# Attention phase: softmax over the memory slots reworked across VectorE and ScalarE, with its semaphores and denominators

A Trainium2 kernel in raw Bass, reviewed for correctness before it was run.

## The reference

~~~python
import numpy as np
import jax
import jax.numpy as jnp
def _softmax(x, axis=-1):
    return jax.nn.softmax(x, axis=axis)
def _gelu(x):
    return jax.nn.gelu(x, approximate=True)
def _silu(x):
    return jax.nn.silu(x)
def _sigmoid(x):
    return jax.nn.sigmoid(x)
def _layernorm(x, axis=-1, eps=1e-05):
    m = jnp.mean(x, axis=axis, keepdims=True)
    v = jnp.var(x, axis=axis, keepdims=True)
    return (x - m) / jnp.sqrt(v + eps)
def _scatter_add(tgt, idx, src, axis=0):
    return tgt.at[idx].add(src)
def _segment_sum(src, seg, n):
    return jax.ops.segment_sum(src, seg, n)
kernel_name = 'mk_macaron_d1_jaxref_r4_27bbfe'
def setup_inputs(seed: int=0):
    np.random.seed(seed)
    _w = jnp.asarray
    def _L0_attn_setup():
        import jax, jax.numpy as jnp
        import numpy as np
        B, T, D = (1, 512, 512)
        H, DK, DV, M = (16, 64, 128, 64)
        KEY_DIM, VALUE_DIM = (H * DK, H * DV)
        EPS = 1e-05
        CLAMP_MIN, CLAMP_MAX = (-32.0, 32.0)
        XAVIER_GAIN = 2.0 ** (-2.5)
        def _chunk_abc(q, k, v, s):
            scale = q.shape[-1] ** (-0.5)
            z = jax.lax.cumlogsumexp(s, axis=2)
            g = jnp.exp(jnp.concatenate([z[:, :, :1], z[:, :, :-1]], axis=2) - z)
            p = jnp.exp(s - z)
            tfirst = lambda x: jnp.moveaxis(x, 2, 0)
            qT, kT, vT, pT, gT = map(tfirst, (q * scale, k, v, p, g))
            b, h = (q.shape[0], q.shape[1])
            hk0 = jnp.zeros((b, h, q.shape[-1], s.shape[-1]), q.dtype)
            def step_k(hk, x):
                q_t, k_t, p_t, g_t = x
                hk = hk * g_t[:, :, None, :] + k_t[..., None] * p_t[:, :, None, :]
                return (hk, jnp.einsum('bhk,bhkm->bhm', q_t, hk))
            _, okT = jax.lax.scan(step_k, hk0, (qT, kT, pT, gT))
            pvT = jax.nn.softmax(okT, axis=-1)
            hv0 = jnp.zeros((b, h, s.shape[-1], v.shape[-1]), q.dtype)
            def step_v(hv, x):
                pv_t, v_t, p_t, g_t = x
                hv = hv * g_t[..., None] + p_t[..., None] * v_t[:, :, None, :]
                return (hv, jnp.einsum('bhm,bhmv->bhv', pv_t, hv))
            _, ovT = jax.lax.scan(step_v, hv0, (pvT, vT, pT, gT))
            return jnp.moveaxis(ovT, 0, 2)
        key = jax.random.key(seed)
        ks = jax.random.split(key, 8)
        def w(k, fan_in, fan_out):
            std = XAVIER_GAIN * np.sqrt(2.0 / (fan_in + fan_out))
            return jax.random.normal(k, (fan_in, fan_out), jnp.float32) * std
        return {'hidden_states': jax.random.normal(ks[0], (B, T, D), jnp.float32), 'Wq': w(ks[1], D, KEY_DIM), 'Wk': w(ks[2], D, KEY_DIM), 'Wv': w(ks[3], D, VALUE_DIM), 'Wg': w(ks[4], D, VALUE_DIM), 'Ws': w(ks[5], D, H * M), 'Wo': w(ks[6], VALUE_DIM, D), 'g_norm_weight': jnp.ones((DV,), jnp.float32)}
    _L0_attn_in = _L0_attn_setup()
    def _L0_ffn_setup():
        import jax, jax.numpy as jnp
        import numpy as np
        DIM = 512
        HIDDEN = 2048
        NUM_EXPERTS = 2
        BATCH, SEQ = (4, 256)
        key = jax.random.key(seed)
        k1, k2, k3, k4 = jax.random.split(key, 4)
        x = jax.random.normal(k1, (BATCH, SEQ, DIM), dtype=jnp.float32)
        w_router = jax.random.normal(k2, (NUM_EXPERTS, DIM), dtype=jnp.float32) * (1.0 / np.sqrt(DIM))
        w_fc = jax.random.normal(k3, (NUM_EXPERTS, HIDDEN, DIM), dtype=jnp.float32) * (1.0 / np.sqrt(DIM))
        w_proj = jax.random.normal(k4, (NUM_EXPERTS, DIM, HIDDEN), dtype=jnp.float32) * (1.0 / np.sqrt(HIDDEN))
        return {'x': x, 'w_router': w_router, 'w_fc': w_fc, 'w_proj': w_proj}
    _L0_ffn_in = _L0_ffn_setup()
    _d = {'L0_attn_hidden_states': _L0_attn_in['hidden_states'], 'L0_attn_Wq': _L0_attn_in['Wq'], 'L0_attn_Wk': _L0_attn_in['Wk'], 'L0_attn_Wv': _L0_attn_in['Wv'], 'L0_attn_Wg': _L0_attn_in['Wg'], 'L0_attn_Ws': _L0_attn_in['Ws'], 'L0_attn_Wo': _L0_attn_in['Wo'], 'L0_attn_g_norm_weight': _L0_attn_in['g_norm_weight'], 'L0_ffn_w_router': _L0_ffn_in['w_router'], 'L0_ffn_w_fc': _L0_ffn_in['w_fc'], 'L0_ffn_w_proj': _L0_ffn_in['w_proj']}
    _x0 = _d['L0_attn_hidden_states']
    _d['L0_attn_hidden_states'] = jax.random.normal(jax.random.fold_in(jax.random.key(seed), 1), (2, 1024, 512), dtype=_x0.dtype)
    del _x0
    return _d
def reference(L0_attn_hidden_states, L0_attn_Wq, L0_attn_Wk, L0_attn_Wv, L0_attn_Wg, L0_attn_Ws, L0_attn_Wo, L0_attn_g_norm_weight, L0_ffn_w_router, L0_ffn_w_fc, L0_ffn_w_proj):
    def _L0_attn_ref(hidden_states, Wq, Wk, Wv, Wg, Ws, Wo, g_norm_weight):
        import jax, jax.numpy as jnp
        import numpy as np
        B, T, D = (1, 512, 512)
        H, DK, DV, M = (16, 64, 128, 64)
        KEY_DIM, VALUE_DIM = (H * DK, H * DV)
        EPS = 1e-05
        CLAMP_MIN, CLAMP_MAX = (-32.0, 32.0)
        XAVIER_GAIN = 2.0 ** (-2.5)
        def _chunk_abc(q, k, v, s):
            scale = q.shape[-1] ** (-0.5)
            z = jax.lax.cumlogsumexp(s, axis=2)
            g = jnp.exp(jnp.concatenate([z[:, :, :1], z[:, :, :-1]], axis=2) - z)
            p = jnp.exp(s - z)
            tfirst = lambda x: jnp.moveaxis(x, 2, 0)
            qT, kT, vT, pT, gT = map(tfirst, (q * scale, k, v, p, g))
            b, h = (q.shape[0], q.shape[1])
            hk0 = jnp.zeros((b, h, q.shape[-1], s.shape[-1]), q.dtype)
            def step_k(hk, x):
                q_t, k_t, p_t, g_t = x
                hk = hk * g_t[:, :, None, :] + k_t[..., None] * p_t[:, :, None, :]
                return (hk, jnp.einsum('bhk,bhkm->bhm', q_t, hk))
            _, okT = jax.lax.scan(step_k, hk0, (qT, kT, pT, gT))
            pvT = jax.nn.softmax(okT, axis=-1)
            hv0 = jnp.zeros((b, h, s.shape[-1], v.shape[-1]), q.dtype)
            def step_v(hv, x):
                pv_t, v_t, p_t, g_t = x
                hv = hv * g_t[..., None] + p_t[..., None] * v_t[:, :, None, :]
                return (hv, jnp.einsum('bhm,bhmv->bhv', pv_t, hv))
            _, ovT = jax.lax.scan(step_v, hv0, (pvT, vT, pT, gT))
            return jnp.moveaxis(ovT, 0, 2)
        b, t, _ = hidden_states.shape
        to_heads = lambda x, d: jnp.transpose(x.reshape(b, t, H, d), (0, 2, 1, 3))
        q = to_heads(hidden_states @ Wq, DK)
        k = to_heads(hidden_states @ Wk, DK)
        v = to_heads(hidden_states @ Wv, DV)
        s = jnp.clip(to_heads(hidden_states @ Ws, M), CLAMP_MIN, CLAMP_MAX)
        o = jnp.transpose(_chunk_abc(q, k, v, s), (0, 2, 1, 3))
        g = (hidden_states @ Wg).reshape(b, t, H, DV)
        o = o * jax.lax.rsqrt(jnp.mean(jnp.square(o), axis=-1, keepdims=True) + EPS) * g_norm_weight
        o = o * (g * jax.nn.sigmoid(g))
        return o.reshape(b, t, VALUE_DIM) @ Wo
    def _L0_ffn_ref(x, w_router, w_fc, w_proj):
        import jax, jax.numpy as jnp
        import numpy as np
        DIM = 512
        HIDDEN = 2048
        NUM_EXPERTS = 2
        BATCH, SEQ = (4, 256)
        bsz, seq, dim = x.shape
        num_experts = w_router.shape[0]
        x_flat = x.reshape(-1, dim)
        logits = x_flat @ w_router.T
        probs = jax.nn.softmax(logits, axis=-1)
        top_idx = jnp.argmax(probs, axis=-1)
        top_weight = jnp.take_along_axis(probs, top_idx[:, None], axis=1)[:, 0]
        h = jnp.einsum('nd,ehd->enh', x_flat, w_fc)
        a = jnp.square(jnp.where(h >= 0, h, 0.5 * h))
        expert_out = jnp.einsum('enh,edh->end', a, w_proj)
        mask = (top_idx[None, :] == jnp.arange(num_experts)[:, None]).astype(x.dtype)
        out = jnp.einsum('end,en->nd', expert_out, mask * top_weight[None, :])
        return out.reshape(bsz, seq, dim)
    x = L0_attn_hidden_states
    x = x + 0.5 * _L0_ffn_ref(_layernorm(x, axis=-1), L0_ffn_w_router, L0_ffn_w_fc, L0_ffn_w_proj)
    x = x + _L0_attn_ref(_layernorm(x, axis=-1), L0_attn_Wq, L0_attn_Wk, L0_attn_Wv, L0_attn_Wg, L0_attn_Ws, L0_attn_Wo, L0_attn_g_norm_weight)
    x = x + 0.5 * _L0_ffn_ref(_layernorm(x, axis=-1), L0_ffn_w_router, L0_ffn_w_fc, L0_ffn_w_proj)
    return x
_drawn_inputs = setup_inputs
def setup_inputs(seed=0):
    import zlib
    import numpy as np
    out = dict(_drawn_inputs(seed))
    spreads = {'L0_attn_g_norm_weight': (1.0, 0.6)}
    factors = {'L0_attn_Wq': 64.0,
     'L0_attn_Wk': 64.0,
     'L0_attn_Wv': 2.853,
     'L0_attn_Wg': 2.726,
     'L0_attn_Ws': 33.692}
    for name, (base, spread) in spreads.items():
        noise = np.random.default_rng([zlib.crc32(name.encode()), seed]).standard_normal(out[name].shape)
        drawn = base * np.exp(spread * noise) if base else spread * noise
        out[name] = jnp.asarray(drawn.astype(out[name].dtype))
    for name, factor in factors.items():
        out[name] = (out[name] * factor).astype(out[name].dtype)
    return out
~~~

## The kernel before

This version passed the check below.

Parts that the change does not touch are left out, as marked.

~~~python
from contextlib import ExitStack
import concourse.bass as bass
from concourse import mybir
F32 = mybir.dt.float32
F32R = mybir.dt.float32r
I32 = mybir.dt.int32
ALU = mybir.AluOpType
ACT = mybir.ActivationFunctionType
AX = mybir.AxisListType
P = 128
BATCH, SEQ, D = 2, 1024, 512
TOK = BATCH * SEQ
TILES = TOK // P
KC = D // P
EPS = 1e-5
EXPERTS, HIDDEN = 2, 2048
HT = HIDDEN // P
GROUP = 512
GROUPS = TOK // GROUP
SLOTS = GROUPS + 1
BLOCK = GROUP // 2
BLOCKS = TOK // BLOCK
GT = GROUP // P
RT = 4
RING = 4
GATHERS = 6
AHEAD = 2
assert HT % RING == 0 and HT == TILES and TILES == RT * GT
HEADS, DK, DV, M = 16, 64, 128, 64
PAIRS = HEADS // 2
CHUNK = P
UNIT = 512
UC = UNIT // CHUNK
UNITS = TOK // UNIT
HALVES = SEQ // UNIT
CLAMP = 32.0
QKS = KC * 3 * P
VG = KC * 4 * P
WO = 2 * D
PIECE = 1024
PIECES = [(0, QKS // 2), (QKS // 2, QKS // 2), (QKS, PIECE), (QKS + PIECE, PIECE), (QKS + VG, WO)]
def phase_constants(nc, top):
    c = {}
    c["ident"] = top.enter_context(nc.sbuf_tensor("ident", [P, P], F32))
    c["causal"] = top.enter_context(nc.sbuf_tensor("causal", [P, P], F32))
    c["ones"] = top.enter_context(nc.sbuf_tensor("ones", [P, P], F32))
    c["later"] = top.enter_context(nc.sbuf_tensor("later", [P, P], F32))
    c["minus_half"] = top.enter_context(nc.sbuf_tensor("minus_half", [P, TILES], F32))
    const_set = top.enter_context(nc.semaphore("const_set"))
    const_done = top.enter_context(nc.semaphore("const_done"))
# ... lines 51 to 78 left out
def phase_feed_forward(nc, top, tag, c, x_in, router, wff, watt, xres, norms, r, aw, half_weight, gather_row, slot_table, sorted_rows, slot_rows,
                       loaded=None, sorted_marks=None, y_out=None):
    with ExitStack() as ctx:
        sb = lambda n, s, d=F32: ctx.enter_context(nc.sbuf_tensor(tag + n, s, d))
        sem = lambda n: top.enter_context(nc.semaphore(tag + n))
# ... lines 84 to 124 left out
        ps_y = [ctx.enter_context(nc.psum_tensor(f"{tag}ff_ps_y{t}", [P, D], F32)) for t in range(GT)]
        ps_h = [ctx.enter_context(nc.psum_tensor(f"{tag}ff_ps_h{t}", [P, GROUP], F32)) for t in range(2)]
        ps_x = [ctx.enter_context(nc.psum_tensor(f"{tag}ff_ps_x{t}", [P, GROUP], F32)) for t in range(2)]
# ... lines 128 to 339 left out
        def _(dve):
# ... lines 341 to 383 left out
            place_step(steps[-1])
            dve.scalar_tensor_tensor(out=mag[:], in0=gap[:], scalar=-1.0, in1=gap[:], op0=ALU.mult, op1=ALU.max).then_inc(mag_done, 1)
            step(dve.tensor_scalar(border[:, 0:1], cum[:, TILES - 1:TILES], -1.0, float(TOK), ALU.mult, ALU.add))
            dve.tensor_scalar(blocks[:], slot[:], float(BLOCK), border[:, 0:1], ALU.mult, ALU.is_lt)
# ... lines 388 to 410 left out
            if y_out is not None:
                dve.tensor_copy(marks[:, :, 0], tok[:])
                step(dve.tensor_tensor(marks[:, :, 1], half_weight[:], inside[:], ALU.mult))
                dve.tensor_tensor(half_weight[:], half_weight[:], marks[:, :, 1], ALU.subtract).then_inc(marks_ready, 1)
            def split_w(j, t):
                dve.wait_ge(w_hi_done, j * HT + t + 1 + RING)
                dve.tensor_tensor(w_lo[:, t % RING, :], stage[:, t % RING, :], w_hi[:, t % RING, :].bitcast(F32),
                                  ALU.subtract).then_inc(w_lo_done, 1)
            def split_x(j, width, k0, k1):
                for k in range(k0, k1):
                    dve.wait_ge(x_hi_done, j * KC + k + 1)
                    dve.tensor_tensor(xT_lo[:, k, 0:width], ps_x[k % 2][:, 0:width], xT_hi[:, k, 0:width].bitcast(F32),
                                      ALU.subtract).then_inc(x_lo_done, 1)
            dve.sem_inc(w_lo_done, RING)
            dve.sem_inc(y_dve, 1)
# ... lines 426 to 430 left out
            def add_row(i):
                dve.wait_ge(loaded[i % GATHERS], loaded_before[i % GATHERS] + 16 * (i // GATHERS + 1))
                dve.scalar_tensor_tensor(out=xres[:, i, :], in0=ring[i % GATHERS], scalar=half_weight[:, i:i + 1],
                                         in1=xres[:, i, :], op0=ALU.mult, op1=ALU.add).then_inc(added, 1)
            def slot_body(j, width, after):
                finishes = y_out is not None and not after
# ... lines 437 to 439 left out
                for t in range(HT):
                    if t == 0:
                        split_w(j, AHEAD)
                    dve.wait_ge(square_done, j * HT + t + 3)
                    dve.tensor_scalar(factor[:, t % 2, 0:width], ps_h[t % 2][:, 0:width], 0.0, 0.25, ALU.is_ge, ALU.max).then_inc(factor_done, 1)
                    dve.wait_ge(factor_done, j * HT + t + 3)
                    dve.tensor_tensor(a[:, t % 2, 0:width], square[:, t % 2, 0:width], factor[:, t % 2, 0:width], ALU.mult).then_inc(a_done, 1)
# ... lines 447 to 455 left out
                    dve.tensor_tensor(a_lo[:, t % RING, 0:width], a[:, t % 2, 0:width], a_hi[:, t % RING, 0:width].bitcast(F32),
                                      ALU.subtract).then_inc(a_lo_done, 1)
                    if after and t + AHEAD >= HT:
                        split_w(j, t + AHEAD)
                if after:
                    split_x(j + 1, after, 2, KC)
                if finishes:
                    dve.wait_ge(back_loaded, 16 * (BLOCK // P))
                    dve.wait_ge(down_done, j * HT + HT + RING)
                    for i in range(BLOCK // P):
                        dve.scalar_tensor_tensor(out=y[:, i, :], in0=ps_y[i][:, :], scalar=late[:, i, 1:2], in1=y[:, i, :],
                                                 op0=ALU.mult, op1=ALU.add).then_inc(back_added, 1)
                    return
                dve.wait_ge(y_free, j + 1)
# ... lines 470 to 526 left out
HK_STEPS = [UC if k % HALVES == 0 else UC - 1 for k in range(UNITS)]
HK_AT = [sum(HK_STEPS[:k]) for k in range(UNITS + 1)]
def phase_attention(nc, top, c, watt, gnorm, slot_rows, gather_row, half_weight, xres, norms, routing, loaded, sorted_rows, aw):
    with ExitStack() as ctx:
        sb = lambda n, s, d=F32: ctx.enter_context(nc.sbuf_tensor(n, s, d))
        sem = lambda n: top.enter_context(nc.semaphore(n))
# ... lines 533 to 535 left out
        gn = sb("at_gn", [DV, 1])
        qT = sb("at_qT", [P, 2, UNIT])
        kT = sb("at_kT", [P, UNIT])
        eT = sb("at_eT", [P, 2, UNIT])
        zT = sb("at_zT", [P, UNIT])
        zlast = sb("at_zlast", [P, 1])
        v = sb("at_v", [P, 2, UC, 2 * DV])
        gate = sb("at_gate", [P, 2, UC, 2 * DV])
        en = sb("at_en", [P, UC, P])
        kn = sb("at_kn", [P, UC, P])
        rzT = sb("at_rzT", [P, UNIT])
        am = sb("at_am", [P, 2, UC, P])
        hk = sb("at_hk", [P, UC, P])
        hv = sb("at_hv", [P, UC, DV])
        okT = sb("at_okT", [P, UNIT])
        ok = sb("at_ok", [P, UC, P])
        pv = sb("at_pv", [P, UC, P])
        pT = sb("at_pT", [P, UNIT])
        u = sb("at_u", [P, 2, UC, DV])
        uT_hi = sb("at_uT_hi", [P, 2, 2, 2 * P], F32R)
        uT_lo = sb("at_uT_lo", [P, 2, 2, 2 * P], F32R)
        highest = sb("at_highest", [P, 2 * UC])
        den = sb("at_den", [P, 2 * UC])
        ss = sb("at_ss", [P, 2 * UC])
        ms = sb("at_ms", [P, 2 * UC])
        coef = sb("at_coef", [P, 2 * UC])
        PJ = [ctx.enter_context(nc.psum_tensor(f"at_pj{b}", [P, 512], F32)) for b in range(2)]
        R = [ctx.enter_context(nc.psum_tensor(f"at_r{b}", [P, 512], F32)) for b in range(6)]
        ring = [x[:, n, :, :].rearrange("p a b -> p (a b)") for x in (am, u) for n in range(2)]
        ring += [hv[:, :, :].rearrange("p a b -> p (a b)"), rzT[:, :]]
        xn = [x[:, :, :].rearrange("p a b -> p (a b)") for x in (en, kn, ok, pv)]
        row_added, shift_done, xn_done, x_turned = sem("at_row_added"), sem("at_shift_done"), sem("at_xn_done"), sem("at_x_turned")
        x_hi, x_lo = sem("at_x_hi"), sem("at_x_lo")
        assert len(ring) == GATHERS == len(R) and len(xn) == UC
        rt_rows = sb("at_rt_rows", [P, UC // 2, D])
        rt_xn = [rt_rows[:, n, :] for n in range(UC // 2)] + [stage[:, n * D:(n + 1) * D] for n in range(UC // 2)]
        rt_spare = [x[:, :, :].rearrange("p a b -> p (a b)") for x in (pv, en, ok, kn)]
        rt_later, rt_total = R[4][:, 0:UC], R[4][:, UC:2 * UC]
        rt_step, is1_done, rank_mm, rows_ready, scattered = (
            sem("at_rt_step"), sem("at_is1_done"), sem("at_rank_mm"), sem("at_rows_ready"), sem("at_scattered"))
        gn_loaded = sem("at_gn_loaded")
        piece_loaded, piece_hi, piece_lo = aw["piece_loaded"], aw["piece_hi"], aw["piece_lo"]
        piece_scaled = sem("at_piece_scaled")
        bn = sb("at_bn", [P, UC, 6])
        mv, vare, nmean, rstd, shift = (norms[n] for n in ("mv", "vare", "nmean", "rstd", "shift"))
        bn_done, mv_done, var_ready, rstd_done = sem("at_bn_done"), sem("at_mv_done"), sem("at_var_ready"), sem("at_rstd_done")
        tiles = lambda m: slice(m * UC, (m + 1) * UC)
        q_mm, k_mm, s_mm, vg_mm = sem("at_q_mm"), sem("at_k_mm"), sem("at_s_mm"), sem("at_vg_mm")
        q_out, k_out, s_clipped, e_done, z_done = sem("at_q_out"), sem("at_k_out"), sem("at_s_clipped"), sem("at_e_done"), sem("at_z_done")
        z_kept = sem("at_z_kept")
        v_out, tanh_done, gate_done = sem("at_v_out"), sem("at_tanh_done"), sem("at_gate_done")
        e_tr, k_tr = sem("at_e_tr"), sem("at_k_tr")
        en_out, kn_out, rz_done = sem("at_en_out"), sem("at_kn_out"), sem("at_rz_done")
        dk_mm, hk_done = sem("at_dk_mm"), sem("at_hk_done")
        a_mm, a_masked = sem("at_a_mm"), sem("at_a_masked")
        ok_mm, ok_scaled, highest_done, ok_shifted = sem("at_ok_mm"), sem("at_ok_scaled"), sem("at_highest_done"), sem("at_ok_shifted")
        pv_done, den_done = sem("at_pv_done"), sem("at_den_done")
        ok_tr, p_tr, p_out = sem("at_ok_tr"), sem("at_p_tr"), sem("at_p_out")
        b_mm, b_masked = sem("at_b_mm"), sem("at_b_masked")
        dv_mm, hv_done = sem("at_dv_mm"), sem("at_hv_done")
        o_mm, squared, ss_done, eps_done, ms_done, coef_done, u_done = (
            sem("at_o_mm"), sem("at_squared"), sem("at_ss_done"), sem("at_eps_done"), sem("at_ms_done"), sem("at_coef_done"), sem("at_u_done"))
        u_tr, u_hi, u_lo = sem("at_u_tr"), sem("at_u_hi"), sem("at_u_lo")
        wo_mm, added = sem("at_wo_mm"), sem("at_added")
        block = ctx.enter_context(nc.Block())
        NP = len(PIECES)
        wq = lambda w, k, part: w[:, k * 3 * P + part * P:k * 3 * P + (part + 1) * P]
        wvg = lambda w, k: w[:, QKS + k * 4 * P:QKS + (k + 1) * 4 * P]
        wo = lambda w, h: w[:, QKS + VG + h * D:QKS + VG + (h + 1) * D]
        def count(i, k, per, done):
            return i * (UNITS * per) + (k * per + done + 1)
        @block.sync
        def _(sp):
            sp.dma_start(gn[:, :], gnorm).then_inc(gn_loaded, 16)
            def load(i, n, pair, piece):
                col, width = PIECES[piece]
                sp.wait_ge(piece_lo, i * NP + n + 4 + 1)
                sp.dma_start(stage[:, 0:width], watt[bass.ds(pair, 1), :, col:col + width].rearrange("a p n -> (a p) n")).then_inc(piece_loaded, 16)
# ... lines 614 to 619 left out
        def _(pool):
            pool.sem_inc(coef_done, 1)
            def lo_piece(n, piece):
                col, width = PIECES[piece]
                pool.wait_ge(piece_hi, n + 1)
                pool.tensor_tensor(w_lo[:, col:col + width], stage[:, 0:width], w_hi[:, col:col + width].bitcast(F32),
                                   ALU.subtract).then_inc(piece_lo, 1)
            def gather(m):
                for t in range(m * UC, (m + 1) * UC):
                    if t >= GATHERS:
                        pool.wait_ge(row_added, t - GATHERS + 1)
                    pool.indirect_dma_start(out=ring[t % GATHERS], out_offset=None, in_=slot_rows,
                                            in_offset=bass.IndirectOffsetOnAxis(ap=gather_row[:, t:t + 1], axis=0)).then_inc(loaded[t % GATHERS], 16)
            gather(0)
            for m in range(UNITS):
# ... lines 635 to 641 left out
            def pair(i, last):
                def norm(k):
                    for h in range(2):
                        cols = slice(h * UC, (h + 1) * UC)
                        pool.wait_ge(ms_done, count(i, k, 2, h + 1))
                        pool.tensor_tensor(coef[:, cols], ms[:, cols], c["minus_half"][:, cols], ALU.pow).then_inc(coef_done, 1)
                pool.wait_ge(piece_loaded, i * (NP * 16) + 5 * 16)
                pool.tensor_tensor(stage[:, 0:WO], stage[:, 0:WO], gn[:, 0:1].to_broadcast([P, WO]), ALU.mult).then_inc(piece_scaled, 1)
                lo_piece(i * NP + 4, 4)
                def next_norm(k):
# ... lines 652 to 675 left out
        def _(act):
# ... lines 677 to 682 left out
            def q_scale(i, k):
                act.wait_ge(q_mm, count(i, k, 1, 0))
                act.activation(qT[:, k % 2, :], PJ[(7 * k) % 2][:, :], ACT.Copy, scale=float(DK) ** -0.5).then_inc(q_out, 1)
            def e_exp(i, k):
                act.wait_ge(s_clipped, count(i, k, 1, 1))
                act.activation(eT[:, k % 2, :], eT[:, k % 2, :], ACT.Exp).then_inc(e_done, 1)
            def vg_read(i, k, t):
                bank = PJ[(7 * k + 3 + t) % 2]
                act.wait_ge(vg_mm, count(i, k, UC, t))
                act.activation(v[:, k % 2, t, :], bank[:, 0:2 * DV], ACT.Copy).then_inc(v_out, 1)
                act.activation(gate[:, k % 2, t, :], bank[:, 2 * DV:4 * DV], ACT.Tanh, scale=0.5).then_inc(tanh_done, 1)
            def norm_and_split(m):
                act.wait_ge(shift_done, m + 1)
                if m > 0:
                    act.wait_ge(x_turned, m * KC)
                for n in range(UC):
                    t = m * UC + n
                    act.activation(xn[n], xres[:, t, :], ACT.Identity, bias=shift[:, t:t + 1], scale=rstd[:, t:t + 1]).then_inc(xn_done, 1)
                for kk in range(KC):
                    act.wait_ge(x_turned, m * KC + kk + 1)
                    act.activation(xT_hi[:, kk, m * UNIT:(m + 1) * UNIT], R[(m * KC + kk) % GATHERS][:, :], ACT.Copy).then_inc(x_hi, 1)
            norm_and_split(0)
            q_scale(0, 0)
            norm_and_split(1)
            norm_and_split(2)
            e_exp(0, 0)
            vg_read(0, 0, 0)
            vg_read(0, 0, 1)
            norm_and_split(3)
            vg_read(0, 0, 2)
            vg_read(0, 0, 3)
            def pair(i, last):
                for k in range(UNITS):
                    more = not last or k < UNITS - 1
                    act.wait_ge(e_tr, count(i, k, 1, 0))
                    act.activation(en[:, :, :], R[0][:, :].rearrange("p (a b) -> p a b", a=UC), ACT.Copy).then_inc(en_out, 1)
                    if more:
                        q_scale(i, k + 1)
                    if k == 0:
                        act.wait_ge(wo_mm, count(i, k, UC, 0))
                        hi_piece(i + 1, 4)
                    if k == UNITS - 1 and more:
                        hi_piece(i * (NP * 16) + 9 * 16, 3)
                    act.wait_ge(ok_shifted, count(i, k, 1, 1))
                    act.activation(pv[:, :, :], ok[:, :, :], ACT.Exp).then_inc(pv_done, 1)
                    if more:
                        e_exp(i, k + 1)
                        vg_read(i, k + 1, 0)
                    if more:
                        vg_read(i, k + 1, 1)
                    if last and k > 0:
                        act.wait_ge(shift_done, UNITS + k)
                        if k > 1:
                            act.wait_ge(scattered, 16 * UC * (k - 1))
                        for t in range((k - 1) * UC, k * UC):
                            act.activation(rt_xn[t % UC], xres[:, t, :], ACT.Identity, bias=shift[:, t:t + 1], scale=rstd[:, t:t + 1]).then_inc(xn_done, 1)
                    if k == UNITS - 2 and not last:
                        act.wait_ge(s_mm, count(i, k + 1, 1, 0))
                        hi_piece(i * (NP * 16) + 6 * 16, 0)
                    for b in range(2):
                        act.wait_ge(o_mm, count(i, k, 2, b))
                        act.activation(u[:, b, :, :].rearrange("p a d -> p (a d)"), R[b][:, :], ACT.Square).then_inc(squared, 1)
                    if more:
                        vg_read(i, k + 1, 2)
                    if k == UNITS - 2 and not last:
                        hi_piece(i * (NP * 16) + 7 * 16, 1)
                    for b in range(2):
                        if more and b == 1:
                            vg_read(i, k + 1, 3)
                        act.wait_ge(u_tr, count(i, k, 2, b))
                        act.activation(uT_hi[:, b, :, :].rearrange("p h t -> p (h t)"), R[2 + b][:, :], ACT.Copy).then_inc(u_hi, 1)
                    if k == UNITS - 2 and not last:
                        hi_piece(i * (NP * 16) + 8 * 16, 2)
            with act.Fori(0, PAIRS - 1) as i:
                pair(i, False)
            pair(PAIRS - 1, True)
        @block.vector
        def _(dve):
            for s in (k_out, s_clipped, z_done, gate_done, kn_out, rz_done, hk_done, a_masked, ok_scaled, highest_done, ok_shifted,
                      den_done, p_out, b_masked, hv_done, ss_done, eps_done, ms_done, u_done, u_lo, added):
                dve.sem_inc(s, 1)
            dve.memset(hk[:, :, :], 0.0)
            n_steps = [0]
            def step(ins):
                n_steps[0] += 1
                ins.then_inc(rt_step, 1)
                dve.wait_ge(rt_step, n_steps[0])
            def k_copy(i, k):
                dve.wait_ge(k_mm, count(i, k, 1, 0))
                dve.tensor_copy(kT[:, :], PJ[(7 * k + 1) % 2][:, :]).then_inc(k_out, 1)
            def s_clip(i, k):
                dve.wait_ge(s_mm, count(i, k, 1, 0))
                dve.tensor_scalar(eT[:, k % 2, :], PJ[(7 * k + 2) % 2][:, :], CLAMP, -CLAMP, ALU.min, ALU.max).then_inc(s_clipped, 1)
            def z_scan(i, k):
                dve.wait_ge(e_done, count(i, k, 1, 1))
                first = k % HALVES == 0
                if not first:
                    dve.wait_ge(z_kept, i * (UNITS // HALVES) + k // HALVES + 1)
                dve.tensor_tensor_scan(out=zT[:, :], data0=eT[:, k % 2, :], data1=eT[:, k % 2, :],
                                       initial=0.0 if first else zlast[:, 0:1], op0=ALU.add, op1=ALU.bypass).then_inc(z_done, 1)
                if first:
                    dve.wait_ge(z_done, count(i, k, 1, 1))
                    dve.tensor_copy(zlast[:, :], zT[:, UNIT - 1:UNIT]).then_inc(z_kept, 1)
            def gate_make(i, k, t):
                dve.wait_ge(tanh_done, count(i, k, UC, t + 1))
                dve.scalar_tensor_tensor(out=gate[:, k % 2, t, :], in0=gate[:, k % 2, t, :], scalar=1.0,
                                         in1=PJ[(7 * k + 3 + t) % 2][:, 2 * DV:4 * DV], op0=ALU.add, op1=ALU.mult).then_inc(gate_done, 1)
            def kn_copy(i, k):
                dve.wait_ge(k_tr, count(i, k, 1, 0))
                dve.tensor_copy(kn[:, :, :], R[1][:, :].rearrange("p (a b) -> p a b", a=UC)).then_inc(kn_out, 1)
            def add_rows(m):
                for t in range(m * UC, (m + 1) * UC + 1):
                    if t < (m + 1) * UC:
                        dve.wait_ge(loaded[t % GATHERS], 16 * (t // GATHERS + 1))
                        dve.scalar_tensor_tensor(out=xres[:, t, :], in0=ring[t % GATHERS], scalar=half_weight[:, t:t + 1],
                                                 in1=xres[:, t, :], op0=ALU.mult, op1=ALU.add).then_inc(row_added, 1)
                    if t > m * UC:
                        dve.wait_ge(row_added, t)
# ... lines 801 to 807 left out
                dve.tensor_scalar(nmean[:, tiles(m)], mv[:, tiles(m), 0], -1.0, None, ALU.mult)
                dve.tensor_scalar(vare[:, tiles(m)], mv[:, tiles(m), 1], EPS, None, ALU.add).then_inc(var_ready, 1)
            def split_lo(m):
                for kk in range(KC):
                    dve.wait_ge(x_hi, m * KC + kk + 1)
                    dve.tensor_tensor(xT_lo[:, kk, m * UNIT:(m + 1) * UNIT], R[(m * KC + kk) % GATHERS][:, :],
                                      xT_hi[:, kk, m * UNIT:(m + 1) * UNIT].bitcast(F32), ALU.subtract).then_inc(x_lo, 1)
            add_rows(0)
            add_rows(1)
# ... lines 817 to 830 left out
            def tile_statistics(i, k, cc):
                dve.wait_ge(added, count(i, k, UC, cc + 1))
                last = dve.bn_stats(bn[:, cc, :], xres[:, k * UC + cc, :])
                if cc == UC - 1:
                    last.then_inc(bn_done, 1)
            def unit_statistics(k):
# ... lines 837 to 841 left out
                dve.tensor_scalar(nmean[:, tiles(k)], mv[:, tiles(k), 0], -1.0, None, ALU.mult)
                dve.tensor_scalar(vare[:, tiles(k)], mv[:, tiles(k), 1], EPS, None, ALU.add).then_inc(var_ready, 1)
            def pair(i, last_pair):
                for k in range(UNITS):
                    more = not last_pair or k < UNITS - 1
                    first = k % HALVES == 0
                    dve.wait_ge(z_done, count(i, k, 1, 1))
                    dve.reciprocal(rzT[:, :], zT[:, :]).then_inc(rz_done, 1)
                    dve.wait_ge(dk_mm, count(i, k, 1, 0))
                    for cc in range(UC if first else UC - 1):
                        to = (cc + 1) % UC
                        for h in range(2):
                            rows, cols = slice(64 * h, 64 * h + 64), slice(64 * h, 64 * h + 64)
                            part = R[5][rows, cc * P + 64 * h:cc * P + 64 * h + 64]
                            if first and cc == 0:
                                last = dve.tensor_copy(hk[rows, to, cols], part)
                            else:
                                last = dve.tensor_tensor(hk[rows, to, cols], part, hk[rows, cc, cols], ALU.add)
                        last.then_inc(hk_done, 1)
                        dve.wait_ge(hk_done, i * HK_AT[UNITS] + HK_AT[k] + cc + 2)
                    for b in range(2):
                        dve.wait_ge(a_mm, count(i, k, 2, b))
                        dve.tensor_tensor(am[:, b, :, :],
                                          R[3 + b][:, :].rearrange("p (a t) -> p a t", a=4),
                                          c["causal"][:, :].rearrange("p (a t) -> p a t", a=1).to_broadcast([P, 4, P]), ALU.mult).then_inc(a_masked, 1)
                    if more:
                        k_copy(i, k + 1)
                    dve.wait_ge(ok_mm, count(i, k, 1, 0))
                    dve.wait_ge(rz_done, count(i, k, 1, 1))
                    dve.tensor_tensor(okT[:, :], R[2][:, :], rzT[:, :], ALU.mult).then_inc(ok_scaled, 1)
                    by_head = lambda x: x.rearrange("p a (h m) -> p (a h) m", h=2)
                    turned_ok = R[5][:, :].rearrange("p (a b) -> p a b", a=UC)
                    spread = lambda x: x[:, :].rearrange("p (a b) -> p a b", b=1).to_broadcast([P, 2 * UC, M])
                    dve.wait_ge(ok_tr, count(i, k, 1, 0))
                    dve.tensor_reduce(highest[:, :], by_head(turned_ok), op=ALU.max, axis=AX.X).then_inc(highest_done, 1)
                    dve.wait_ge(highest_done, count(i, k, 1, 1))
                    dve.tensor_tensor(by_head(ok[:, :, :]), by_head(turned_ok), spread(highest), ALU.subtract).then_inc(ok_shifted, 1)
                    if more:
                        s_clip(i, k + 1)
                    dve.wait_ge(pv_done, count(i, k, 1, 1))
                    dve.tensor_reduce(den[:, :], pv[:, :, :].rearrange("p a (h m) -> p h a m", h=2), op=ALU.add, axis=AX.X).then_inc(den_done, 1)
                    dve.wait_ge(p_tr, count(i, k, 1, 0))
                    dve.tensor_tensor(pT[:, :], R[3][:, :], rzT[:, :], ALU.mult).then_inc(p_out, 1)
                    if more:
                        gate_make(i, k + 1, 0)
                    dve.wait_ge(den_done, count(i, k, 1, 1))
                    dve.scalar_tensor_tensor(out=ms[:, :], in0=den[:, :], scalar=4.0 * EPS, in1=den[:, :], op0=ALU.mult, op1=ALU.mult).then_inc(eps_done, 1)
                    if last_pair and k > 0:
                        for cc in range(UC):
                            tile_statistics(i, k - 1, cc)
                        unit_statistics(k - 1)
                    for b in range(2):
                        dve.wait_ge(b_mm, count(i, k, 2, b))
                        dve.tensor_tensor(am[:, b, :, :],
                                          R[4 + b][:, :].rearrange("p (a t) -> p a t", a=4),
                                          c["causal"][:, :].rearrange("p (a t) -> p a t", a=1).to_broadcast([P, 4, P]), ALU.mult).then_inc(b_masked, 1)
                    dve.wait_ge(dv_mm, count(i, k, 1, 0))
                    for cc in range(UC if first else UC - 1):
                        to = (cc + 1) % UC
                        part = R[2][:, cc * DV:(cc + 1) * DV]
                        if first and cc == 0:
                            last = dve.tensor_copy(hv[:, to, :], part)
                        else:
                            last = dve.tensor_tensor(hv[:, to, :], part, hv[:, cc, :], ALU.add)
                        last.then_inc(hv_done, 1)
                        dve.wait_ge(hv_done, i * HK_AT[UNITS] + HK_AT[k] + cc + 2)
                    if more:
                        gate_make(i, k + 1, 1)
                        z_scan(i, k + 1)
                    if last_pair and k > 0:
# ... lines 912 to 916 left out
                        choose(dve, step, routing, tiles(k - 1), is1_done)
                    dve.wait_ge(eps_done, count(i, k, 1, 1))
                    for b in range(2):
                        cols = slice(4 * b, 4 * b + 4)
                        dve.wait_ge(squared, count(i, k, 2, b + 1))
                        dve.tensor_reduce(ss[:, cols], u[:, b, :, :], op=ALU.add, axis=AX.X).then_inc(ss_done, 1)
                        dve.wait_ge(ss_done, count(i, k, 2, b + 1))
                        dve.scalar_tensor_tensor(out=ms[:, cols], in0=ss[:, cols], scalar=4.0 / DV, in1=ms[:, cols], op0=ALU.mult, op1=ALU.add).then_inc(ms_done, 1)
                    dve.wait_ge(coef_done, count(i, k, 2, 2))
                    for b in range(2):
                        for cc, h in ((2 * b, 0), (2 * b, 1), (2 * b + 1, 0), (2 * b + 1, 1)):
                            last = dve.scalar_tensor_tensor(out=u[:, h, cc, :], in0=R[h][:, cc * P:(cc + 1) * P], scalar=coef[:, 4 * h + cc:4 * h + cc + 1],
                                                            in1=gate[:, k % 2, cc, h * DV:(h + 1) * DV], op0=ALU.mult, op1=ALU.mult)
                        last.then_inc(u_done, 1)
                    if last_pair and k > 0:
                        place(dve, step, routing, tiles(k - 1), rt_later, rt_total, rank_mm, 2 * k, rows_ready)
                    for b in range(2):
# ... lines 934 to 936 left out
                        dve.tensor_tensor(uT_lo[:, b, :, :].rearrange("p h t -> p (h t)"), R[2 + b][:, :],
                                          uT_hi[:, b, :, :].rearrange("p h t -> p (h t)").bitcast(F32), ALU.subtract).then_inc(u_lo, 1)
                    if more:
                        gate_make(i, k + 1, 3)
                        kn_copy(i, k + 1)
                    for cc in range(UC):
                        dve.wait_ge(wo_mm, count(i, k, UC, cc + 1))
                        dve.tensor_tensor(xres[:, k * UC + cc, :], R[4 + cc % 2][:, :], xres[:, k * UC + cc, :], ALU.add).then_inc(added, 1)
                        if not more:
                            tile_statistics(i, k, cc)
# ... lines 947 to 952 left out
        def _(pe):
# ... lines 954 to 963 left out
            def project_q(i, k):
                pe.wait_ge(gate_done, count(i, k, UC, -1))
                turned(i, k, 0, q_mm)
            def project_k(i, k):
                pe.wait_ge(gate_done, count(i, k, UC, 0))
                turned(i, k, 1, k_mm)
            def project_s(i, k):
                pe.wait_ge(q_out, count(i, k, 1, 1))
                turned(i, k, 2, s_mm)
            def project_vg(i, k, t):
                if t == 0:
                    pe.wait_ge(k_out, count(i, k, 1, 1))
                elif t == 1:
                    pe.wait_ge(s_clipped, count(i, k, 1, 1))
                else:
                    pe.wait_ge(gate_done, count(i, k, UC, t - 1))
                tok = slice((k % UNITS) * UNIT + t * P, (k % UNITS) * UNIT + (t + 1) * P)
                for kk in range(KC):
# ... lines 982 to 1010 left out
            def turn_ek(i, k):
# ... lines 1012 to 1014 left out
                last.then_inc(e_tr, 1)
                pe.wait_ge(k_out, count(i, k, 1, 1))
                for cc in range(UC):
                    last = pe.transpose(R[1][:, chunk(cc)], kT[:, chunk(cc)], c["ident"][:])
                last.then_inc(k_tr, 1)
            turn_ek(0, 0)
            def pair(i, last_pair):
                for k in range(UNITS):
# ... lines 1023 to 1029 left out
                    pe.wait_ge(en_out, count(i, k, 1, 1))
                    pe.wait_ge(kn_out, count(i, k, 1, 1))
                    pe.wait_ge(added, count(i, k, UC, 0))
                    for cc in range(UC if first else UC - 1):
                        for h in range(2):
# ... lines 1035 to 1043 left out
                    if more:
                        project_k(i, k + 1)
                    pe.wait_ge(u_lo, count(i, k, 2, 0))
                    pe.wait_ge(a_masked, count(i, k, 2, 2))
                    for cc in range(UC):
                        for h in range(2):
                            last = pe.matmul(R[2][half(h), chunk(cc)], en[:, cc, half(h)], am[:, h, cc, :],
                                             start=(cc == 0), stop=(first and cc == 0), skip_group_check=True)
                    pe.wait_ge(hk_done, i * HK_AT[UNITS] + HK_AT[k + 1] + 1)
                    for cc in range(1 if first else 0, UC):
                        last = pe.matmul(R[2][:, chunk(cc)], hk[:, cc, :], qT[:, b2, chunk(cc)], start=False, stop=True, skip_group_check=True)
                    last.then_inc(ok_mm, 1)
                    if more:
                        project_s(i, k + 1)
                    pe.wait_ge(ok_scaled, count(i, k, 1, 1))
                    for cc in range(UC):
                        last = pe.transpose(R[5][:, chunk(cc)], okT[:, chunk(cc)], c["ident"][:])
# ... lines 1061 to 1063 left out
                    if more:
                        project_vg(i, k + 1, 0)
                    pe.wait_ge(pv_done, count(i, k, 1, 1))
                    for cc in range(UC):
                        last = pe.transpose(R[3][:, chunk(cc)], pv[:, cc, :], c["ident"][:])
                    last.then_inc(p_tr, 1)
                    if more:
                        project_vg(i, k + 1, 1)
                    pe.wait_ge(p_out, count(i, k, 1, 1))
                    for cc in range(UC):
                        for h in range(2):
# ... lines 1075 to 1083 left out
                    for h in range(2):
                        pe.wait_ge(b_masked, count(i, k, 2, h + 1))
                        for cc in range(UC):
                            last = pe.matmul(R[h][:, chunk(cc)], am[:, h, cc, :], v[:, b2, cc, h * DV:(h + 1) * DV],
# ... lines 1088 to 1125 left out
def macaron(nc, x, wff, router, watt, gnorm, out):
    sorted_rows = nc.dram_tensor("sorted_rows", [TOK, D], F32, kind="Internal").ap()
    sorted_marks = nc.dram_tensor("sorted_marks", [TOK, 2], F32, kind="Internal").ap()
    slot_rows = nc.dram_tensor("slot_rows", [TOK + BLOCK, D], F32, kind="Internal").ap()
    with ExitStack() as top:
        sb = lambda n, s, d=F32: top.enter_context(nc.sbuf_tensor(n, s, d))
# ... lines 1132 to 1142 left out
        for n in ("piece_loaded", "piece_hi", "piece_lo"):
            aw[n] = top.enter_context(nc.semaphore("at_" + n))
        loaded = [top.enter_context(nc.semaphore(f"loaded{n}")) for n in range(GATHERS)]
# ... lines 1146 to 1154 left out
def kernel(**inputs):
# ... lines 1156 to 1176 left out
    args = [nc.dram_tensor(n, a.shape, mybir.dt.from_np(a.dtype), kind="ExternalInput").ap() for n, a in arrays.items()]
    out = nc.dram_tensor("out", [TOK, D], F32, kind="ExternalOutput").ap()
# ... lines 1179 to 1182 left out
~~~

## The change

The softmax numerator should be computed straight from the transposed scores in PSUM, so that VectorE no longer writes a shifted copy to SBUF or reduces the denominator itself. VectorE negates the scores as it scales them, so a minimum over each head's 64 slots is already the bias that ScalarE needs. ScalarE then runs eight `Exp` activations with `scale=-1.0` and that bias, one per chunk and head, and each leaves its row sum in `den` through `accum_out`. Three VectorE passes and three semaphores give way to one minimum pass and one semaphore.

~~~diff
--- before.py
+++ after.py
@@ -553,9 +553,9 @@
         pT = sb("at_pT", [P, UNIT])
         u = sb("at_u", [P, 2, UC, DV])
         uT_hi = sb("at_uT_hi", [P, 2, 2, 2 * P], F32R)
         uT_lo = sb("at_uT_lo", [P, 2, 2, 2 * P], F32R)
-        highest = sb("at_highest", [P, 2 * UC])
+        lowest = sb("at_lowest", [P, 2 * UC])
         den = sb("at_den", [P, 2 * UC])
         ss = sb("at_ss", [P, 2 * UC])
         ms = sb("at_ms", [P, 2 * UC])
         coef = sb("at_coef", [P, 2 * UC])
@@ -587,10 +587,10 @@
         e_tr, k_tr = sem("at_e_tr"), sem("at_k_tr")
         en_out, kn_out, rz_done = sem("at_en_out"), sem("at_kn_out"), sem("at_rz_done")
         dk_mm, hk_done = sem("at_dk_mm"), sem("at_hk_done")
         a_mm, a_masked = sem("at_a_mm"), sem("at_a_masked")
-        ok_mm, ok_scaled, highest_done, ok_shifted = sem("at_ok_mm"), sem("at_ok_scaled"), sem("at_highest_done"), sem("at_ok_shifted")
-        pv_done, den_done = sem("at_pv_done"), sem("at_den_done")
+        ok_mm, ok_scaled, lowest_done = sem("at_ok_mm"), sem("at_ok_scaled"), sem("at_lowest_done")
+        pv_done = sem("at_pv_done")
         ok_tr, p_tr, p_out = sem("at_ok_tr"), sem("at_p_tr"), sem("at_p_out")
         b_mm, b_masked = sem("at_b_mm"), sem("at_b_masked")
         dv_mm, hv_done = sem("at_dv_mm"), sem("at_hv_done")
         o_mm, squared, ss_done, eps_done, ms_done, coef_done, u_done = (
@@ -722,10 +722,16 @@
                         act.wait_ge(wo_mm, count(i, k, UC, 0))
                         hi_piece(i + 1, 4)
                     if k == UNITS - 1 and more:
                         hi_piece(i * (NP * 16) + 9 * 16, 3)
-                    act.wait_ge(ok_shifted, count(i, k, 1, 1))
-                    act.activation(pv[:, :, :], ok[:, :, :], ACT.Exp).then_inc(pv_done, 1)
+                    act.wait_ge(lowest_done, count(i, k, 1, 1))
+                    act.wait_ge(eps_done, count(i, k, 1, 0))
+                    for cc in range(UC):
+                        for h in range(2):
+                            n = 2 * cc + h
+                            last = act.activation(pv[:, cc, h * M:(h + 1) * M], R[5][:, cc * P + h * M:cc * P + (h + 1) * M], ACT.Exp,
+                                                  bias=lowest[:, n:n + 1], scale=-1.0, accum_out=den[:, h * UC + cc:h * UC + cc + 1])
+                    last.then_inc(pv_done, 1)
                     if more:
                         e_exp(i, k + 1)
                         vg_read(i, k + 1, 0)
                     if more:
@@ -757,10 +763,10 @@
                 pair(i, False)
             pair(PAIRS - 1, True)
         @block.vector
         def _(dve):
-            for s in (k_out, s_clipped, z_done, gate_done, kn_out, rz_done, hk_done, a_masked, ok_scaled, highest_done, ok_shifted,
-                      den_done, p_out, b_masked, hv_done, ss_done, eps_done, ms_done, u_done, u_lo, added):
+            for s in (k_out, s_clipped, z_done, gate_done, kn_out, rz_done, hk_done, a_masked, ok_scaled, lowest_done,
+                      p_out, b_masked, hv_done, ss_done, eps_done, ms_done, u_done, u_lo, added):
                 dve.sem_inc(s, 1)
             dve.memset(hk[:, :, :], 0.0)
             n_steps = [0]
             def step(ins):
@@ -867,25 +873,20 @@
                     if more:
                         k_copy(i, k + 1)
                     dve.wait_ge(ok_mm, count(i, k, 1, 0))
                     dve.wait_ge(rz_done, count(i, k, 1, 1))
-                    dve.tensor_tensor(okT[:, :], R[2][:, :], rzT[:, :], ALU.mult).then_inc(ok_scaled, 1)
+                    dve.scalar_tensor_tensor(out=okT[:, :], in0=R[2][:, :], scalar=-1.0, in1=rzT[:, :], op0=ALU.mult, op1=ALU.mult).then_inc(ok_scaled, 1)
                     by_head = lambda x: x.rearrange("p a (h m) -> p (a h) m", h=2)
                     turned_ok = R[5][:, :].rearrange("p (a b) -> p a b", a=UC)
-                    spread = lambda x: x[:, :].rearrange("p (a b) -> p a b", b=1).to_broadcast([P, 2 * UC, M])
                     dve.wait_ge(ok_tr, count(i, k, 1, 0))
-                    dve.tensor_reduce(highest[:, :], by_head(turned_ok), op=ALU.max, axis=AX.X).then_inc(highest_done, 1)
-                    dve.wait_ge(highest_done, count(i, k, 1, 1))
-                    dve.tensor_tensor(by_head(ok[:, :, :]), by_head(turned_ok), spread(highest), ALU.subtract).then_inc(ok_shifted, 1)
+                    dve.tensor_reduce(lowest[:, :], by_head(turned_ok), op=ALU.min, axis=AX.X).then_inc(lowest_done, 1)
                     if more:
                         s_clip(i, k + 1)
-                    dve.wait_ge(pv_done, count(i, k, 1, 1))
-                    dve.tensor_reduce(den[:, :], pv[:, :, :].rearrange("p a (h m) -> p h a m", h=2), op=ALU.add, axis=AX.X).then_inc(den_done, 1)
                     dve.wait_ge(p_tr, count(i, k, 1, 0))
                     dve.tensor_tensor(pT[:, :], R[3][:, :], rzT[:, :], ALU.mult).then_inc(p_out, 1)
                     if more:
                         gate_make(i, k + 1, 0)
-                    dve.wait_ge(den_done, count(i, k, 1, 1))
+                    dve.wait_ge(pv_done, count(i, k, 1, 1))
                     dve.scalar_tensor_tensor(out=ms[:, :], in0=den[:, :], scalar=4.0 * EPS, in1=den[:, :], op0=ALU.mult, op1=ALU.mult).then_inc(eps_done, 1)
                     if last_pair and k > 0:
                         for cc in range(UC):
                             tile_statistics(i, k - 1, cc)
~~~

## The check

The check is the build for the chip, then a run in the instruction-level simulator with its race detector on. The run must end, and the outputs must be finite and agree with the reference within bounds. The ways it can end:

A. it passes
B. a data race: two accesses to the same memory (SBUF, PSUM or DRAM) that nothing orders, a PSUM bank conflict among them
C. a semaphore race: a wait that different increments can meet, or an increment or clear that is not ordered with a wait and can change what the wait sees
D. deadlock or hang: instructions wait on each other for ever, whether the build finds the cycle, the simulator stops, or the run times out
E. NaN or inf turns up in an output or on the way
F. wrong values: finite, but they differ from the reference by more than the check allows
G. a read of memory that was never written or still holds another tile's data, or an access out of bounds
H. the build refuses the kernel: no space, an operand or instruction that the hardware rules do not allow, or a check of the builder such as low-precision accumulation
I. the chip stops the program with an error

## The review, before the run

**Algebra.** `okT` becomes `(R[2] * -1.0) * rzT`, so R[5] holds -ok after the transpose. `lowest = min(-ok) = -max(ok)`. The activation computes `exp(-1 * (-ok) + lowest) = exp(ok - max)`. The largest entry gives exp(0) = 1, so nothing overflows and no denominator is below about 1. The Trainium skill's ScalarE page describes scale and bias as one fused multiply-add before the lookup, so the shift is as exact as the old subtract.

**Indices.** `by_head` flattens `(a h)`, so the minimum of chunk cc and head h is in column 2*cc+h. The code reads `lowest[:, n:n + 1]` with `n = 2 * cc + h`. The PSUM slice `cc*P + h*M` matches `pv[:, cc, h*M:(h+1)*M]`. The old `den` came from `p h a m`, column h*UC+a, and `accum_out` uses `h * UC + cc`. All eight columns of `lowest` and `den` are written before any is read.

**R[5], the riskiest buffer, because its reader is now ScalarE.**
- PE transposes into it, `ok_tr` releases the VectorE minimum, and `lowest_done` releases ScalarE. The write and both reads are therefore ordered.
- VectorE then touches PJ and R[3], and does not return to R[5] until `b_masked`, so two engines never meet on that bank.
- The next PE write to R[5] is the masked-score matmul read by `R[4 + b]`. It follows `pe.wait_ge(pv_done, ...)` and `p_out`, so all eight activations have finished.

**pv.** The earlier readers are the PE transposes of trip k-1, which precede `ok_tr` of trip k in PE order. In the last pair, `rt_spare` reuses `pv`. If VectorE writes it as scratch, that write follows its `p_tr` wait and precedes its `lowest_done` of the next trip. `ok` is now only scratch, and removing its accesses can only remove conflicts.

**den.** ScalarE writes it and VectorE reads it after `dve.wait_ge(pv_done, count(i, k, 1, 1))`. The next write waits for `eps_done` at `count(i, k, 1, 0)` = 4i+k+1. With the initial `sem_inc` and one increment per trip, that value means exactly that the previous trip's read is finished. At i=k=0 it is 1, which the initial increment meets.

**lowest.** VectorE overwrites it in trip k+1, after it waited for `pv_done` of trip k. The ScalarE reads are complete by then.

**Semaphore counts.** `lowest_done` gets one initial increment and one per trip, and the wait is 4i+k+2. `pv_done` still gets one increment per trip, on the last activation. One release at the end of an in-order run is already used for `hk` and `u` on VectorE. The removed names also leave the initialisation list, and no shown line still uses them.

**Deadlock.** ScalarE waits for `lowest_done(k)`. Before it, VectorE needs `ok_tr(k)`, which does not depend on this exponential. `s_clip(k+1)` runs before VectorE's `pv_done` wait. The moved wait sits after `gate_make(k+1, 0)`, which needs `vg_read(k+1, 0)`. ScalarE issues that after the exponentials and `e_exp(k+1)`, whose `s_clipped` is already available. `p_tr` already implies `pv_done`. No cycle appears.

**v, gate and eT double buffers.** ScalarE's writes for k+1 previously followed `ok_shifted(k)` and now follow `lowest_done(k)`. That increment also comes after `ok_tr(k)` and after all VectorE work of trip k-1, so they keep the same protection.

**Operand rules.** The new `scalar_tensor_tensor` has one PSUM input. ScalarE may read fp32 PSUM, and the outputs are fp32 in SBUF. The function set is unchanged.

**Least trust.** `accum_out` deserves the least trust. It must start afresh for each activation, and the increment on the last activation must cover the accumulator write as well as `pv`. If it added to old contents, the first trip would read unwritten `den`. An accumulator output that replaces its destination is the ordinary reading, and each call has its own column. Any left-out use of a removed name would break the build, but none is implied by the shown flow.

Chances: A 90%, B 3%, C 1%, D 1%, E 1%, F 2%, G 1%, H 1%, I 0%.

Forecast: A.

## The result

The version deadlocked.

~~~text
DeadlockException: Deadlock detected!
simulate(): machine quiescent with 47 timeline(s) still parked — deadlock:
  core 0 I-10444: parked on SemWait { wait: SyncWait { sync_type: semaphore, id: 104, ant_name: Some("at_piece_lo"), wait_mode: sem_ge_reg, wait_value: None, wait_reg: Some("SP_tmp_3387") }, receive_overhead_ns: 0 }
  core 0 I-3523: parked on SemWait { wait: SyncWait { sync_type: semaphore, id: 204, ant_name: Some("at_ms_done"), wait_mode: sem_ge_reg, wait_value: None, wait_reg: Some("Pool_tmp_3520") }, receive_overhead_ns: 35 }
  core 0 I-3525: parked on DeviceAcquire { device: Engine { engine: Pool, component: WAIT_STAGE }, role: OTHER, parts: DeviceParts { mask: 65535, mode: 0 } }
  core 0 I-3820: parked on SemWait { wait: SyncWait { sync_type: semaphore, id: 151, ant_name: Some("at_shift_done"), wait_mode: sem_ge_imm, wait_value: Some(5), wait_reg: None }, receive_overhead_ns: 8 }
  core 0 I-3821: parked on DeviceAcquire { device: Engine { engine: Activation, component: WAIT_STAGE }, role: OTHER, parts: DeviceParts { mask: 65535, mode: 0 } }
  core 0 I-3822: parked on DeviceAcquire { device: Engine { engine: Activation, component: WAIT_STAGE }, role: OTHER, parts: DeviceParts { mask: 65535, mode: 0 } }
  core 0 I-3823: parked on DeviceAcquire { device: Engine { engine: Activation, component: WAIT_STAGE }, role: OTHER, parts: DeviceParts { mask: 65535, mode: 0 } }
  core 0 I-3825: parked on DeviceAcquire { device: Engine { engine: Activation, component: WAIT_STAGE }, role: OTHER, parts: DeviceParts { mask: 65535, mode: 0 } }
  core 0 I-4455: parked on SemWait { wait: SyncWait { sync_type: semaphore, id: 201, ant_name: Some("at_squared"), wait_mode: sem_ge_reg, wait_value: None, wait_reg: Some("DVE_tmp_4411") }, receive_overhead_ns: 7 }
  core 0 I-4457: parked on DeviceAcquire { device: Engine { engine: DVE, component: WAIT_STAGE }, role: OTHER, parts: DeviceParts { mask: 65535, mode: 0 } }
  core 0 I-4459: parked on DeviceAcquire { device: Engine { engine: DVE, component: WAIT_STAGE }, role: OTHER, parts: DeviceParts { mask: 65535, mode: 0 } }
  core 0 I-5814: parked on DeviceAcquire { device: Engine { engine: PE, component: WAIT_STAGE }, role: OTHER, parts: DeviceParts { mask: 65535, mode: 0 } }
  core 0 I-5814: parked on SemWait { wait: SyncWait { sync_type: semaphore, id: 206, ant_name: Some("at_u_done"), wait_mode: sem_ge_reg, wait_value: None, wait_reg: Some("PE_tmp_5762") }, receive_overhead_ns: 29 }
[cut]
~~~

## The repair

A later version passed the same check. Against the failing version:

~~~diff
--- before.py
+++ after.py
@@ -722,21 +722,21 @@
                         act.wait_ge(wo_mm, count(i, k, UC, 0))
                         hi_piece(i + 1, 4)
                     if k == UNITS - 1 and more:
                         hi_piece(i * (NP * 16) + 9 * 16, 3)
                     act.wait_ge(lowest_done, count(i, k, 1, 1))
                     act.wait_ge(eps_done, count(i, k, 1, 0))
                     for cc in range(UC):
                         for h in range(2):
                             n = 2 * cc + h
-                            last = act.activation(pv[:, cc, h * M:(h + 1) * M], R[5][:, cc * P + h * M:cc * P + (h + 1) * M], ACT.Exp,
+                            exp = act.activation(pv[:, cc, h * M:(h + 1) * M], R[5][:, cc * P + h * M:cc * P + (h + 1) * M], ACT.Exp,
                                                   bias=lowest[:, n:n + 1], scale=-1.0, accum_out=den[:, h * UC + cc:h * UC + cc + 1])
-                    last.then_inc(pv_done, 1)
+                    exp.then_inc(pv_done, 1)
                     if more:
                         e_exp(i, k + 1)
                         vg_read(i, k + 1, 0)
                     if more:
                         vg_read(i, k + 1, 1)
                     if last and k > 0:
                         act.wait_ge(shift_done, UNITS + k)
                         if k > 1:
                             act.wait_ge(scattered, 16 * UC * (k - 1))
~~~

## Why

**The fault.** ScalarE's section defines `def pair(i, last):`, where `last` is a Boolean that marks the final head pair. The change assigns to the same name inside that function: `last = act.activation(pv[:, cc, h * M:(h + 1) * M], ...)`, so that it can write `last.then_inc(pv_done, 1)`. From then on `last` is an instruction object, which Python takes as true. The loop body is traced by `pair(i, False)`, so from the first softmax onward its remaining conditions are evaluated as if it were the final pair.

**What was emitted.** At k=0, `more` is computed before the overwrite, and `if last and k > 0` is closed by k. At k=1 the condition is true, so the body emits `act.wait_ge(shift_done, UNITS + k)`. TOK is 2048 and UNIT is 512, so UNITS is 4 and the threshold is 5. The message shows `at_shift_done` with `wait_value: Some(5)`.

**Why 5 is never reached.** The four `norm_and_split(m)` calls wait for `m + 1`, up to 4, and ScalarE passed them. The next increments belong to routing statistics. On VectorE, `unit_statistics(k - 1)` runs only under `if last_pair and k > 0`, and VectorE's flag is still correct. The line that increments `shift_done` is left out above, but the message shows that the value stayed below 5. The threshold is an immediate, so its first occurrence, i=0 and k=1, is where ScalarE stops.

**Who waits for whom.**
- On ScalarE, the `shift_done` wait comes before the `Square` activations of the same trip, which increment `squared`. These never run.
- On VectorE, `dve.wait_ge(squared, count(i, k, 2, b + 1))` stands before `ms_done` and `u_done`. VectorE parks at `squared`. Its wait value is in a register, which fits the `Fori` body.
- Pool parks at `ms_done` in `norm`, and PE at `u_done`. Both increments stand later in VectorE's code.
- SP parks at `piece_lo`, which Pool increments in `lo_piece`.
- VectorE cannot reach the final pair, whose statistics would raise `shift_done`. That closes the cycle.

**More damage behind it.** With `last` true, `more` is false at k=3, so the loop body loses `q_scale(i, k + 1)`, `e_exp`, the `vg_read` calls and `hi_piece(..., 3)`. At k=2, `not last` is false, so pieces 0, 1 and 2 are not split for the next pair. Deleting only the `shift_done` wait would therefore have left the next pair without its inputs (not run).

**The repair.** The activation result is renamed to `exp`, and `exp.then_inc(pv_done, 1)` follows. The parameter `last` keeps its Boolean, so the routing block is traced only for `pair(PAIRS - 1, True)` and the prefetches return. This cures the cause and silences nothing: no instruction operand or semaphore of the softmax changes. The negated scores, the minimum, `accum_out`, the `eps_done` wait and the moved `pv_done` wait all stand in the version that passed, so none of them caused the failure.

**Not settled.** The exact `piece_lo` value that SP waits for is in a register that is not printed, and the message is cut. Whether SP would have stopped elsewhere once the `hi_piece` calls were gone is not shown.

## On a chip

The same program would hang on a chip, because the unreachable `shift_done` wait is part of the emitted instruction stream and not an objection of the checker. This rests on the code, and on the Trainium skill's page "Debugging Trainium Hangs", which lists unsatisfiable semaphore waits as a cause of kernel hangs; no chip run is shown.

## The review in hindsight

The review chose A and gave a deadlock 1%. It described the increment and read past the name: "One release at the end of an in-order run is already used for `hk` and `u` on VectorE." It took the idiom as carried over safely, without checking what `last` already meant in ScalarE's function.

The printed lines showed it. VectorE's function is `def pair(i, last_pair):` and PE's likewise, which leaves `last` free there for an instruction. ScalarE's is `def pair(i, last):`, and `if last and k > 0:` stands a few lines below the new loop.

The deadlock paragraph then traced ScalarE as the source was meant to run and ended "No cycle appears." It never re-evaluated `more`, `if last and k > 0` and `not last` after the assignment. The name check went only one way: "Any left-out use of a removed name would break the build". The names that the change assigns were not checked.

The algebra, indices, `den` ordering and `accum_out` reading were right: the later version keeps those lines and passed.

## What to carry to other kernels

When a change adds an assignment inside a kernel-building function, look up every other use of that name in the function, its parameters first. Python flags decide at trace time which instructions exist, so a flag overwritten by an instruction object can add waits and drop producers with no build error. An idiom copied from another engine's section needs this check, since the same name may be free in one and taken in the other. Then evaluate the conditions that run after the new lines, including those above them in later loop trips such as `more`, for each call, here `pair(i, False)`, and compare every emitted wait with the increments that can come before it.
